# A change to a kernel

A Trainium2 kernel in Tile for eight cores. Each change is traced through the code before it is run; then its result is given, and at the end why.

## The inputs

From the reference program:

~~~python
kernel_name = 'mk_macaron_d1_jaxref_r8_3f96a9'
~~~

The reference program's inputs, by name, type and shape, before any split over the cores:

~~~text
L0_attn_x: bfloat16 [2, 1024, 128]
L0_attn_W_in: bfloat16 [128, 128]
L0_attn_W_k: bfloat16 [256, 128]
L0_attn_W_v: bfloat16 [256, 128]
L0_attn_W_q: bfloat16 [256, 128]
L0_attn_W_beta: bfloat16 [256, 128]
L0_attn_b_beta: bfloat16 [8, 32]
L0_attn_W_out: bfloat16 [128, 256]
L0_ffn_centroids: bfloat16 [64, 128]
L0_ffn_expert_biases: bfloat16 [64]
L0_ffn_Ws_up: bfloat16 [128, 64]
L0_ffn_Ws_down: bfloat16 [64, 128]
L0_ffn_W_up: bfloat16 [64, 128, 64]
L0_ffn_W_down: bfloat16 [64, 64, 128]
~~~

## The kernel

This version passes the check below.

~~~python
import contextlib
from concourse import mybir
import concourse.bass as bass
from concourse.masks import make_identity
F32 = mybir.dt.float32
BF = mybir.dt.bfloat16
AF = mybir.ActivationFunctionType
OP = mybir.AluOpType
AX = mybir.AxisListType
D = 128
E = 64
NP = E // 2
TOK = 256
HALO = 64
GS = 16
W = HALO - GS
DECAY = 0.85
L = 32
C = TOK // L
T = TOK + HALO
NS = W + L
SEAM = 1.5 * 2.0 ** -7
def input_shard_spec():
    return {}
class Ctx:
    pass
def load_consts(g):
    nc, cp = g.nc, g.cp
    ins = g.ins
    g.eps = cp.tile([128, 1], F32, name="eps")
    nc.vector.memset(g.eps[:], 1e-5)
    g.junk = cp.tile([128, 1], F32, name="junk")
    g.identf = cp.tile([128, 128], F32, name="identf")
    make_identity(nc, g.identf[:])
    g.ident = cp.tile([128, 128], BF, name="ident")
    nc.vector.tensor_copy(g.ident[:], g.identf[:])
    preload(g, AF.Sqrt, g.eps)
def preload(g, func, after):
    g.nc.scalar.activation(g.junk[:1], after[:1, :1], func, scale=0.0)
def load_weights(g):
    nc, cp, ins = g.nc, g.cp, g.ins
    g.wup = cp.tile([128, E, 64], BF, name="wup")
    g.wdn = cp.tile([128, 2, NP // 2, D], BF, name="wdn")
    g.cent = cp.tile([64, D], BF, name="cent")
    g.brep = cp.tile([128, E], BF, name="brep")
    g.wsup = cp.tile([128, 128], BF, name="wsup")
    g.wsdn = cp.tile([128, D], BF, name="wsdn")
    def up(eng, lo, hi):
        eng.dma_start(out=g.wup[:, lo:hi, :], in_=ins["L0_ffn_W_up"][lo:hi, :, :].rearrange("e d f -> d e f"))
    def down(eng, a, lo, hi):
        src = ins["L0_ffn_W_down"][32 * a:32 * a + 32, :, :].rearrange("e (i r) d -> (e i) r d", i=4)
        eng.dma_start(out=g.wdn[:, a, lo:hi, :], in_=src[:, lo:hi, :])
    nc.gpsimd.memset(g.wsup[:, 64:], 0.0)
    nc.gpsimd.memset(g.wsdn[64:], 0.0)
    nc.scalar.dma_start(out=g.cent[:], in_=ins["L0_ffn_centroids"][:, :])
    nc.scalar.dma_start(out=g.brep[:], in_=ins["L0_ffn_expert_biases"][:].unsqueeze(0).to_broadcast([128, E]))
    nc.scalar.dma_start(out=g.wsup[:, :64], in_=ins["L0_ffn_Ws_up"][:, :])
    up(nc.scalar, 0, 8)
    nc.gpsimd.dma_start(out=g.wsdn[:64], in_=ins["L0_ffn_Ws_down"][:, :])
    up(nc.sync, 8, 20)
    up(nc.sync, 20, 32)
    for r in (0, 8):
        down(nc.sync, 0, r, r + 8)
    up(nc.sync, 32, 48)
    up(nc.sync, 48, 64)
    for r in (0, 8):
        down(nc.sync, 1, r, r + 8)
def load_attention_weights(g):
    nc, cp, ins = g.nc, g.cp, g.ins
    g.wnat = {}
    for n, ch in (("W_in", 1), ("W_k", 2), ("W_q", 2), ("W_v", 2), ("W_beta", 2)):
        t = cp.tile([128, ch, D], BF, name="nat_" + n)
        nc.sync.dma_start(out=t[:], in_=ins["L0_attn_" + n][:, :].rearrange("(c p) d -> p c d", p=128))
        g.wnat[n] = t
    g.wonat = cp.tile([128, 256], BF, name="nat_wo")
    nc.sync.dma_start(out=g.wonat[:], in_=ins["L0_attn_W_out"][:, :])
    g.bb = cp.tile([1, 256], BF, name="bb")
    nc.sync.dma_start(out=g.bb[:], in_=ins["L0_attn_b_beta"][:, :].rearrange("h n -> (h n)").unsqueeze(0))
def build_consts(g):
    nc, cp = g.nc, g.cp
    t = g.irep0 = cp.tile([128, 32], F32, name="irep0")
    nc.vector.tensor_reduce(t[:], g.identf[:].rearrange("p (u i) -> p i u", u=4), axis=AX.X, op=OP.add)
    g.irep = cp.tile([128, 4, 32], BF, name="irep")
    nc.vector.tensor_copy(g.irep[:], t[:].unsqueeze(1).to_broadcast([128, 4, 32]))
def build_masks(g):
    nc, cp = g.nc, g.cp
    t2 = cp.tile([128, 4], F32, name="cmask0")
    nc.vector.tensor_reduce(t2[:], g.identf[:].rearrange("p (a c x) -> p c a x", a=4, c=4), axis=AX.XY, op=OP.add)
    g.cmask = cp.tile([128, 4, 32], BF, name="cmask")
    nc.vector.tensor_copy(g.cmask[:], t2[:].unsqueeze(2).to_broadcast([128, 4, 32]))
def build_key_masks(g):
    nc, cp = g.nc, g.cp
    g.ksc = cp.tile([128, 1], F32, name="ksc")
    nc.vector.tensor_reduce(g.ksc[:], g.identf[:].rearrange("p (b x) -> p b x", x=8)[:, :, 0:4], axis=AX.XY, op=OP.add,
                            negate=True)
    g.kmask = cp.tile([128, 4, 32], BF, name="kmask")
    nc.vector.tensor_scalar(g.kmask[:], g.cmask[:], g.ksc[:], None, op0=OP.mult)
def build_rest(g):
    nc, cp = g.nc, g.cp
    g.bones = cp.tile([128, 128], BF, name="bones")
    nc.gpsimd.memset(g.bones[:], 0.0)
    for u in range(4):
        nc.gpsimd.memset(g.bones[32 * u:32 * u + 32, 32 * u:32 * u + 32], 1.0)
    g.bonesf = cp.tile([128, 128], F32, name="bonesf")
    nc.gpsimd.tensor_copy(g.bonesf[:], g.bones[:])
    g.onesf = cp.tile([128, 128], F32, name="onesf")
    nc.gpsimd.memset(g.onesf[:], 1.0)
    g.ones = cp.tile([1, 128], BF, name="ones")
    nc.gpsimd.memset(g.ones[:], 1.0)
    hmt = cp.tile([128, 8], F32, name="hmt")
    nc.gpsimd.memset(hmt[:], 1.0)
    nc.gpsimd.memset(hmt[:, 0:8:4], 0.0)
    g.hm = cp.tile([128, 1], F32, name="hm")
    pv = nc.gpsimd.partition_id()
    nc.gpsimd.tensor_copy(g.hm[:], hmt[:, bass.ds(pv, 1)])
    rk = cp.tile([128, 32], F32, name="rk")
    for i in range(32):
        nc.gpsimd.memset(rk[:, i:i + 1], -DECAY ** (GS - 1 - i) if i < GS else 0.0)
    nc.gpsimd.tensor_tensor(rk[:], rk[:], g.irep0[:], op=OP.mult)
    g.rk = rk
def build_weights(g):
    g.gw = g.cp.tile([128, 1], F32, name="gw")
    g.nc.vector.tensor_reduce(g.gw[:], g.rk[:], axis=AX.X, op=OP.add)
def alloc_scan(g):
    nc, cp = g.nc, g.cp
    NB, G = T // L, C // 2
    def zeroed(shape, name, eng):
        t = cp.tile(shape, BF, name=name)
        dims = "abcde"[:len(shape) - 1]
        eng.memset(t[:].rearrange("p %s -> p (%s)" % (" ".join(dims), " ".join(dims))).bitcast(F32), 0.0)
        return t
    g.KQ = zeroed([128, L, NB, 2, 8], "KQ", nc.gpsimd)
    g.VT = zeroed([128, L, NB, 2, 8], "VT", nc.gpsimd)
    g.DR = [[zeroed([128, 128], "DR%d_%d" % (q, k), nc.gpsimd) for k in range(3)] for q in range(G)]
    g.DH = [zeroed([128, L + 1, 128], "DH%d" % q, nc.gpsimd) for q in range(G)]
    g.xstart = [cp.tile([128, 128], BF, name="xst%d" % q) for q in range(G)]
    g.xend = [cp.tile([128, 128], BF, name="xen%d" % q) for q in range(G)]
def transpose_weight(g, bank, n):
    src = g.wnat[n]
    ch = src.shape[1]
    t = g.wT[n] = g.cp.tile([128, ch * 128], BF, name="T_" + n)
    p = bank(BF)
    for c in range(ch):
        g.nc.tensor.transpose(p[:, c * 128:c * 128 + 128], src[:, c, :], g.ident[:])
    yield 1
    g.nc.vector.tensor_copy(t[:], p[:, :ch * 128])
def transpose_w_out(g, bank):
    nc, cp = g.nc, g.cp
    wrep = cp.tile([128, 4, 2, 2, 32], BF, name="wrep")
    g.worep = cp.tile([128, 4, D], BF, name="worep")
    for c in range(2):
        yield 1
        nc.vector.tensor_copy(wrep[:, :, c], g.wonat[:].rearrange("p (h u i) -> p u h i", h=2, u=4))
        yield 1
    for h in range(0, 4, 2):
        p = bank(BF)
        for k in range(2):
            nc.tensor.transpose(p[:, k * 128:k * 128 + 128], wrep[:, h + k].rearrange("p c h i -> p (c h i)"), g.ident[:])
        yield 1
        nc.vector.tensor_copy(g.worep[:, h:h + 2, :].rearrange("p h d -> p (h d)"), p[:, :256])
        yield 1
def later(fn, *args):
    yield 1
    fn(*args)
def ln_stats(g, sb, xt, sizes):
    nc = g.nc
    k = len(sizes)
    mv = sb.tile([128, k, 2], F32, name="ln_mv", tag="ln_mv", bufs=1)
    rs = sb.tile([128, k], F32, name="ln_rs", tag="ln_rs", bufs=1)
    if min(sizes) < 128:
        nc.vector.memset(mv[:], 1.0)
    sts = [sb.tile([128, 6], F32, name="ln_st") for _ in sizes]
    for i, n in enumerate(sizes):
        nc.vector.bn_stats(sts[i][:n], xt[i][:n])
    for i, n in enumerate(sizes):
        nc.vector.bn_aggr(mv[:n, i, :], sts[i][:n])
    nc.scalar.activation(rs[:], mv[:, :, 1], AF.Sqrt, bias=g.eps[:])
    preload(g, AF.Silu, rs)
    ri = sb.tile([128, k], F32, name="ln_ri", tag="ln_ri", bufs=1)
    nc.vector.reciprocal(ri[:], rs[:])
    return mv, ri
def layernorm(g, sb, xt, sizes, outs):
    mv, ri = ln_stats(g, sb, xt, sizes)
    for i, n in enumerate(sizes):
        g.nc.vector.tensor_scalar(outs[i][:n], xt[i][:n], mv[:n, i, 0:1], ri[:n, i:i + 1], op0=OP.subtract, op1=OP.mult)
def ffn(g, src, dst, sizes, tagp, then=None, mid={}, ph_bufs=2, ahead=4, warm=0, ordered=False):
    nc, tc = g.nc, g.tc
    offs = [sum(sizes[:i]) for i in range(len(sizes))]
    tiles = list(enumerate(sizes))
    TT = sum(sizes)
    wide = len(sizes) > 2
    with tc.sbuf_pool(name=tagp + "sb", bufs=1) as sb1, tc.sbuf_pool(name=tagp + "wk", bufs=3) as sb, \
            tc.psum_pool(name=tagp + "py", bufs=1) as py, tc.psum_pool(name=tagp + "pw", bufs=1) as pw, \
            tc.psum_pool(name=tagp + "ph", bufs=ph_bufs) as p1, \
            contextlib.nullcontext() if ordered else tc.manual_schedule(engines={
                mybir.EngineType.PE, mybir.EngineType.DVE, mybir.EngineType.Activation}):
        def bank(dt=F32):
            return pw.tile([128, 512 if dt == F32 else 1024], dt, name="wb", tag="wb", bufs=3)
        if wide:
            yT = py.tile([128, TT], F32, name="yT")
        else:
            ys = [py.tile([128, D], F32, name="y%d" % i) for i in range(len(sizes))]
        def junk(n):
            for _ in range(n):
                nc.tensor.matmul((yT if wide else ys[0])[:, :128], lhsT=g.ident[:], rhs=g.ident[:], start=True, stop=True)
        xdt, idt = (BF, g.ident) if wide else (F32, g.identf)
        xT = sb1.tile([128, TT], F32, name="xT")
        xnT = sb1.tile([128, TT], BF, name="xnT")
        cwT = sb1.tile([128, 2, TT], BF, name="cwT")
        s2 = sb1.tile([128, len(sizes)], F32, name="s2")
        nc.vector.memset(s2[:], 1.0)
        pt = bank(xdt)
        for i, n in tiles:
            nc.tensor.transpose(pt[:, offs[i]:offs[i] + n], src[i][:n], idt[:n, :n])
        nc.scalar.copy(xT[:], pt[:, :TT])
        pa = bank()
        for i, n in tiles:
            nc.tensor.matmul(pa[:n, E * i:E * i + E], lhsT=xT[:, offs[i]:offs[i] + n], rhs=g.centT[:], start=True, stop=True)
        junk(warm)
        mv, ri = ln_stats(g, sb, src, sizes)
        xns = [sb1.tile([128, D], BF, name="xn%d" % i) for i in range(len(sizes))]
        for i, n in tiles:
            nc.vector.tensor_scalar(xns[i][:n], src[i][:n], mv[:n, i, 0:1], ri[:n, i:i + 1], op0=OP.subtract, op1=OP.mult)
        hri = sb1.tile([128, len(sizes)], F32, name="hri")
        nc.vector.tensor_scalar(hri[:], ri[:], 0.5, None, op0=OP.mult)
        pt = bank(BF)
        for i, n in tiles:
            nc.tensor.transpose(pt[:, offs[i]:offs[i] + n], xns[i][:n], g.ident[:n, :n])
        nc.scalar.copy(xnT[:], pt[:, :TT])
        bis, ths = [], []
        for i, n in tiles:
            bi = sb.tile([128, E], F32, name="bi")
            nc.vector.scalar_tensor_tensor(bi[:n], pa[:n, E * i:E * i + E], ri[:n, i:i + 1], g.brep[:n], op0=OP.mult, op1=OP.add)
            bis.append(bi)
        for i, n in tiles:
            th = sb.tile([128, E], F32, name="th")
            nc.scalar.activation(th[:n], pa[:n, E * i:E * i + E], AF.Tanh, scale=hri[:n, i:i + 1])
            ths.append(th)
        m8s, rps, mks, w2s = ([sb.tile([128, k], F32, name=nm) for _ in sizes]
                              for nm, k in (("m8", 8), ("rp", E), ("mk", E), ("w2", E)))
        for i, n in tiles:
            nc.vector.max(m8s[i][:n], bis[i][:n])
        for i, n in tiles:
            nc.vector.match_replace(out=rps[i][:n], in_to_replace=m8s[i][:n], in_values=bis[i][:n], imm_value=-3.0e38)
        for i, n in tiles:
            nc.vector.tensor_tensor(mks[i][:n], rps[i][:n], bis[i][:n], op=OP.not_equal)
        for i, n in tiles:
            nc.vector.scalar_tensor_tensor(w2s[i][:n], ths[i][:n], 1.0, mks[i][:n], op0=OP.add, op1=OP.mult, accum_out=s2[:n, i:i + 1])
        r2 = sb.tile([128, len(sizes)], F32, name="r2", bufs=1)
        nc.vector.tensor_scalar(r2[:], s2[:], 2e-8, None, op0=OP.add)
        nc.vector.reciprocal(r2[:], r2[:])
        def expert_weights(a, wait=False):
            cws = []
            if wait:
                yield 1
            for i, n in tiles:
                cw = sb.tile([128, 32, 4], BF, name="cw")
                nc.vector.tensor_scalar(cw[:n], w2s[i][:n, 32 * a:32 * a + 32].unsqueeze(2).to_broadcast([n, 32, 4]),
                                        r2[:n, i:i + 1], None, op0=OP.mult)
                cws.append(cw)
            yield 1
            pc = bank(BF)
            for i, n in tiles:
                nc.tensor.transpose(pc[:, offs[i]:offs[i] + n], cws[i][:n].rearrange("p e i -> p (e i)"), g.ident[:n, :n])
            yield 1
            nc.vector.tensor_copy(cwT[:, a, :], pc[:, :TT])
        def down(w, hw, start, stop):
            if wide:
                nc.tensor.matmul(yT[:], lhsT=w, rhs=hw, start=start, stop=stop)
            else:
                for i, n in tiles:
                    nc.tensor.matmul(ys[i][:n], lhsT=hw[:, offs[i]:offs[i] + n], rhs=w, start=start, stop=stop)
        groups = list(range(-2, NP, 2))
        hs = {}
        def first(p):
            ph = p1.tile([128, 2, 512 if wide else TT], F32, name="ph", tag="ph")
            k = 1 if p < 0 else 2
            for c in range(k):
                a, r = divmod(p + c, NP // 2)
                w = g.wsup[:] if p < 0 else g.wup[:, 32 * a:32 * a + 32, :].rearrange("d e (i r) -> d (e i) r", i=4)[:, :, r]
                nc.tensor.matmul(ph[:, c, :TT], lhsT=w, rhs=xnT[:], start=True, stop=True)
            h = hs[p] = sb1.tile([128, k, TT], BF, name="h%d" % p)
            nc.scalar.activation(h[:], ph[:, :k, :TT], AF.Silu)
        def second(p):
            if p < 0:
                down(g.wsdn[:], hs[p][:, 0], True, False)
                return
            a, r = divmod(p, NP // 2)
            hw = sb.tile([128, 2, TT], BF, name="hw")
            nc.vector.tensor_tensor(hw[:], hs[p][:], cwT[:, a, :].unsqueeze(1).to_broadcast([128, 2, TT]), op=OP.mult)
            for c in range(2):
                down(g.wdn[:, a, r + c, :], hw[:, c], False, p + c == NP - 1)
        side = []
        for k in range(len(groups) + ahead):
            if k in mid:
                side.append(mid[k](bank))
            if k == ahead + 2:
                side.append(expert_weights(1, True))
            if k < len(groups):
                first(groups[k])
            if k == ahead - 1:
                for _ in expert_weights(0):
                    pass
            side = [x for x in side if next(x, None) is not None]
            if k >= ahead:
                second(groups[k - ahead])
            side = [x for x in side if next(x, None) is not None]
        if then:
            preload(g, then, hs[groups[-1]][:, 0])
        if wide:
            ysb = sb1.tile([128, TT], F32, name="ysb")
            nc.vector.tensor_copy(ysb[:], yT[:])
            ys = [bank()[:, :D] for _ in sizes]
            for i, n in tiles:
                nc.tensor.transpose(ys[i][:n], ysb[:, offs[i]:offs[i] + n], g.identf[:])
        for i, n in tiles:
            nc.vector.scalar_tensor_tensor(dst[i][:n], ys[i][:n], 0.5, src[i][:n], op0=OP.mult, op1=OP.add)
def warm_up(g, bank, n):
    for _ in range(n):
        g.nc.tensor.matmul(bank[:], lhsT=g.ident[:], rhs=g.wup[:, 0:8, :].rearrange("p e f -> p (e f)"), start=True, stop=True)
def attention(g, xt, sizes):
    nc, tc = g.nc, g.tc
    offs = [sum(sizes[:i]) for i in range(len(sizes))]
    NB = T // L
    G = C // 2
    with tc.sbuf_pool(name="at", bufs=1) as a1, tc.sbuf_pool(name="atw", bufs=2) as aw:
        KQ, VT, DH, DR = g.KQ, g.VT, g.DH, g.DR
        brep = a1.tile([128, L, NB, 64], BF, name="betarep")
        KN2 = a1.tile([128, NS, 128], BF, name="KN2")
        xnT = a1.tile([128, T], BF, name="axnT")
        xpT = a1.tile([128, 1 + T + L - 1], BF, name="axpT")
        xps = a1.tile([128, L, NB], BF, name="axps")
        nc.gpsimd.memset(xpT[:], 0.0)
        xp = xpT[:, 1:1 + T]
        bd = nc.dram_tensor("beta_d", [4, T, 64], BF)
        AHEAD = 8
        def window(t, s):
            b, r = divmod(s, L)
            return t[:, r, b:b + C, :, :].rearrange("p c h x -> p (c h x)")
        with tc.psum_pool(name="ap0", bufs=8) as p0:
            def bank(dt=F32):
                return p0.tile([128, 512 if dt == F32 else 1024], dt, name="bk", tag="bk")
            xns = [aw.tile([128, D], BF, name="axn%d" % i, bufs=1) for i in range(len(sizes))]
            layernorm(g, aw, xt, sizes, xns)
            px = bank()
            for i, n in enumerate(sizes):
                o = offs[i]
                pt = bank(BF)
                nc.tensor.transpose(pt[:, :n], xns[i][:n], g.ident[:n, :n])
                nc.vector.tensor_copy(xnT[:, o:o + n] if i == 0 else xnT[:, HALO + i - 1:T:2], pt[:, :n])
            nc.tensor.matmul(px[:, :T], lhsT=g.wT["W_in"][:], rhs=xnT[:], start=True, stop=True)
            nc.scalar.activation(xp[:, :HALO], px[:, :HALO], AF.Silu, scale=g.hm[:])
            nc.scalar.activation(xp[:, HALO:], px[:, HALO:T], AF.Silu)
            nc.vector.tensor_copy(xps[:].rearrange("p s b -> p b s"), xpT[:, 1 + GS:1 + GS + T].rearrange("p (b s) -> p b s", s=L))
            cs = [slice(hh * 128, hh * 128 + 128) for hh in range(2)]
            ss = aw.tile([128, 3, 8], F32, name="ss", bufs=1)
            nc.gpsimd.memset(ss[:], 1.0)
            order = tc.manual_schedule(engines={mybir.EngineType.PE, mybir.EngineType.DVE, mybir.EngineType.Activation,
                                                mybir.EngineType.Pool})
            order.__enter__()
            pk = [bank() for _ in sizes]
            kt = [aw.tile([128, 256], BF, name="kt%d" % i, bufs=1) for i in range(len(sizes))]
            for i, n in enumerate(sizes):
                nc.tensor.matmul(pk[i][:n, :256], lhsT=xp[:, offs[i]:offs[i] + n], rhs=g.wT["W_k"][:], start=True, stop=True)
                sq = aw.tile([128, 256], F32, name="sq", bufs=3)
                nc.scalar.activation(sq[:n], pk[i][:n, :256], AF.Square)
                nc.vector.tensor_reduce(ss[:n, i, :], sq[:n].rearrange("p (h j) -> p h j", h=8), axis=AX.X, op=OP.add)
            preload(g, AF.Sqrt, sq)
            rn = aw.tile([128, 3, 8], F32, name="rn", bufs=1)
            nc.scalar.activation(rn[:], ss[:], AF.Sqrt)
            preload(g, AF.Silu, rn[:, 0])
            def blocks(dst, src, eng, us=range(4)):
                for u in us:
                    r = slice(32 * u, 32 * u + 32)
                    eng(dst(u)[r].rearrange("p s b -> p b s"), src[r].rearrange("p (b s) -> p b s", s=L))
            act, dve, pool = nc.scalar.copy, nc.vector.tensor_copy, nc.gpsimd.tensor_copy
            pvs = []
            for hh in range(2):
                pv = bank()
                nc.tensor.matmul(pv[:, :T], lhsT=g.wT["W_v"][:, cs[hh]], rhs=xpT[:, 1 + GS:1 + GS + T], start=True, stop=True)
                pvs.append(pv[:, :T])
            xf = xps[:].rearrange("p s b -> p (s b)")
            pbs = []
            for o in range(0, T, 128):
                n = min(128, T - o)
                pb = bank()
                nc.tensor.matmul(pb[:n, :256], lhsT=g.ones[:, :n], rhs=g.bb[:], start=True, stop=False)
                nc.tensor.matmul(pb[:n, :256], lhsT=xf[:, o:o + n], rhs=g.wT["W_beta"][:], start=False, stop=True)
                pbs.append((o, n, pb))
            def v_blocks(hh, eng, us):
                blocks(lambda u: VT[:, :, :, hh, u], pvs[hh], eng, us)
            vs = aw.tile([128, T], BF, name="vs", bufs=1)
            nc.vector.tensor_copy(vs[:], pvs[0])
            blocks(lambda u: VT[:, :, :, 0, u], vs[:], pool)
            v_blocks(1, dve, (0,))
            ra = aw.tile([128, 3, 8], F32, name="ra", bufs=1)
            nc.vector.tensor_scalar(ra[:], rn[:], -1.0, -1e-6, op0=OP.mult, op1=OP.add)
            nc.vector.reciprocal(ra[:], ra[:])
            for i, n in enumerate(sizes):
                nc.vector.tensor_tensor(kt[i][:n].rearrange("p (h j) -> p h j", h=8), pk[i][:n, :256].rearrange("p (h j) -> p h j", h=8),
                                        ra[:n, i, :].unsqueeze(2).to_broadcast([n, 8, 32]), op=OP.mult)
            pkT = [bank(BF) for _ in range(2)]
            for hh in range(2):
                nc.tensor.transpose(pkT[hh][:, T:T + GS], DR[0][0][:GS, :], g.ident[:GS, :GS])
            for i, n in enumerate(sizes):
                for hh in range(2):
                    nc.tensor.transpose(pkT[hh][:, offs[i]:offs[i] + n], kt[i][:n, cs[hh]], g.ident[:n, :n])
            for o, n, pb in pbs:
                tb = aw.tile([128, 256], F32, name="tb", bufs=3)
                nc.scalar.activation(tb[:n], pb[:n, :256], AF.Tanh, scale=0.5)
                bt = aw.tile([128, 4, 2, 32], BF, name="bt", bufs=3)
                nc.vector.tensor_scalar(bt[:n].rearrange("p u h i -> p h u i"), tb[:n].rearrange("p (h u i) -> p h u i", h=2, u=4),
                                        0.5, 0.5, op0=OP.mult, op1=OP.add)
                nc.sync.dma_start(out=bd[:, o:o + n, :].rearrange("u t x -> t u x"), in_=bt[:n].rearrange("p u h i -> p u (h i)"))
                bl = brep[:].rearrange("p s b x -> p (s b) x")
                for lo, hi in ((0, 10), (10, 40), (40, 128)) if o == 0 else ((o, o + n),):
                    src = bd[:, lo:hi, :].rearrange("u t x -> u (t x)").unsqueeze(1).to_broadcast([4, 32, (hi - lo) * 64])
                    nc.sync.dma_start(out=bl[:, lo:hi, :].rearrange("p t x -> p (t x)"), in_=src)
            pgv = []
            for i, n in enumerate(sizes):
                pv = bank()
                nc.tensor.matmul(pv[:n, :256], lhsT=xp[:, offs[i]:offs[i] + n], rhs=g.wT["W_v"][:], start=True, stop=True)
                pgv.append(pv)
            v_blocks(1, act, (3,))
            gv = []
            for i, n in enumerate(sizes):
                t = aw.tile([128, 256], BF, name="gv%d" % i, bufs=1)
                nc.scalar.activation(t[:n], pgv[i][:n, :256], AF.Copy, scale=g.gw[:n])
                gv.append(t)
            for hh in range(2):
                blocks(lambda u: KQ[:, :, :, hh, u], pkT[hh][:, GS:GS + T], dve)
            pkf = bank()
            for hh in range(2):
                pq = bank()
                nc.tensor.matmul(pq[:, :T], lhsT=g.wT["W_q"][:, cs[hh]], rhs=xpT[:, GS:GS + T], start=True, stop=True)
                blocks(lambda u: KQ[:, :, :, hh, 4 + u], pq[:, :T], act)
            v_blocks(1, dve, (1, 2))
            X0 = a1.tile([128, G, 2, 2, 32], BF, name="X0")
            X = [X0[:, q].rearrange("p c h i -> p (c h i)") for q in range(G)]
            warm_up(g, pkf, 3)
            for row, cs_ in enumerate(((0, 2, 6), (1, 3, 7), (4,), (5,))):
                pg = bank()
                for k, c in enumerate(cs_):
                    tok = L * c
                    i = 0 if tok < HALO else 1 + (tok - HALO) // 128
                    r = slice(tok - offs[i], tok - offs[i] + 32)
                    for h in range(8):
                        hh, u = divmod(h, 4)
                        nc.tensor.matmul(pg[32 * u:32 * u + 32, 64 * k + 32 * hh:64 * k + 32 * hh + 32], lhsT=kt[i][r, 32 * h:32 * h + 32],
                                         rhs=gv[i][r, 32 * h:32 * h + 32], start=True, stop=True)
                for k, n in ((0, 2), (2, 1)) if len(cs_) == 3 else ((0, 1),):
                    q, cl = divmod(cs_[k], 2)
                    nc.scalar.copy(X0[:, q:q + n, cl].rearrange("p q h i -> p q (h i)"),
                                   pg[:, 64 * k:64 * (k + n)].rearrange("p (q x) -> p q x", q=n))
            warm_up(g, pkf, 3)
            pkn = pkf[:].bitcast(BF)
            for s in range(AHEAD):
                nc.tensor.transpose(pkn[:, s * 128:s * 128 + 128], window(KQ, s), g.ident[:])
            for s, n, eng in ((0, 4, dve), (4, 4, dve)):
                eng(KN2[:, s:s + n, :].rearrange("p s x -> p (s x)"), pkn[:, s * 128:(s + n) * 128])
            order.__exit__(None, None, None)
        cell = a1.tile([128, 2, 4, C, L], BF, name="cell")
        xstart, xend = g.xstart, g.xend
        with tc.psum_pool(name="pu", bufs=1) as pu, tc.psum_pool(name="pr", bufs=3) as pr, \
                tc.psum_pool(name="pm", bufs=1) as pm, tc.sbuf_pool(name="xs", bufs=2) as xs:
            def kn_transpose(s0, n):
                pk = pm.tile([128, n, 128], BF, name="pkn", tag="pm")
                for s in range(s0, s0 + n):
                    nc.tensor.transpose(pk[:, s - s0, :], window(KQ, s), g.ident[:])
                return s0, n, pk
            def kn_evacuate(s0, n, pk):
                if s0 < W:
                    nc.scalar.copy(KN2[:, s0:s0 + n, :], pk[:])
                else:
                    nc.scalar.activation(KN2[:, s0:s0 + n, :], pk[:], AF.Copy, scale=g.ksc[:])
            def cell_tile():
                return pm.tile([128, 8, C, 2, 4], F32, name="pto", tag="pm")
            def cell_mm(pt, s0, lo, hi):
                for s in range(s0 + lo, s0 + hi):
                    for q in range(G):
                        idq = g.ident[:, 32 * q:32 * q + 32].rearrange("p (a x) -> p a x", x=8)[:, :, 4:8]
                        nc.tensor.matmul(pt[:, s - s0, 2 * q:2 * q + 2].rearrange("p c h u -> p (c h u)"),
                                         lhsT=DH[q][:, s + 1, :], rhs=idq, start=True, stop=True)
            def cell_act(s0, n, pt):
                sil = aw.tile([128, n, C, 2, 4], BF, name="sil")
                nc.scalar.activation(sil[:].rearrange("p s c h u -> p (s c h u)"), pt[:].rearrange("p s c h u -> p (s c h u)"), AF.Silu)
                for hh in range(2):
                    nc.vector.tensor_tensor(cell[:, hh, :, :, s0:s0 + n].rearrange("p u c s -> p s c u"),
                                            pt[:, :, :, hh, :], sil[:, :, :, hh, :], op=OP.mult)
            cells, done = {}, (0, 0)
            Rt, bst, dlt = {}, {}, {}
            def v_mm(s, q):
                R = pr.tile([128, 128], F32, name="R", tag="R")
                Rt[s, q] = R
                if s < NS:
                    nc.tensor.matmul(R[:], lhsT=window(VT, s), rhs=g.irep[:].rearrange("p c i -> p (c i)"),
                                     start=True, stop=False)
            def front(s, q):
                rows = slice(32 * q, 32 * q + 32)
                R = Rt.pop((s, q))
                nc.tensor.matmul(R[:], lhsT=window(KQ, s), rhs=X[q], start=s == NS, stop=True)
                if s < NS:
                    bs = xs.tile([128, 2, 64], BF, name="bs%d" % q)
                    b, r = divmod(s, L)
                    (nc.gpsimd if q % 2 == 0 else nc.vector).tensor_tensor(
                        bs[:], X[q].rearrange("p (c x) -> p c x", c=2), brep[:, r, b + 2 * q:b + 2 * q + 2, :], op=OP.mult)
                    bst[s, q] = bs
                dl = DH[q][:, s - W, :] if s >= W else DR[q][s % 3][:]
                nc.vector.tensor_tensor(dl[rows], R[rows, :], (g.cmask if s >= W else g.kmask)[rows].rearrange("p c i -> p (c i)"), op=OP.mult)
                dlt[s, q] = dl
            Ut = {}
            def back_b(s, q):
                if s == NS:
                    return
                bs = bst.pop((s, q))
                U = pu.tile([128, 128], F32, name="U%d" % q)
                nc.tensor.matmul(U[:], lhsT=g.ident[:], rhs=bs[:].rearrange("p c x -> p (c x)"), start=True, stop=False)
                Ut[s, q] = U
            def back(s, q):
                dl = dlt.pop((s, q))
                if s == NS:
                    return
                U = Ut.pop((s, q))
                nc.tensor.matmul(U[:], lhsT=KN2[:, s, :], rhs=dl, start=False, stop=True)
                xn = xstart[q] if s == W - 1 else xend[q] if s == NS - 1 else xs.tile([128, 128], BF, name="X%d" % q)
                nc.scalar.activation(xn[:], U[:], AF.Tanh)
                X[q] = xn[:]
            ticks = [(s, q) for s in range(NS + 1) for q in range(G)]
            with tc.manual_schedule(engines={mybir.EngineType.PE, mybir.EngineType.DVE, mybir.EngineType.Activation,
                                             mybir.EngineType.Pool}):
                v_mm(*ticks[0])
                for n in range(len(ticks) + 2):
                    q = n % G
                    prev = ticks[n - 2] if n >= 2 else None
                    if q == 0 and n < len(ticks):
                        front(*ticks[n])
                    if prev:
                        back_b(*prev)
                    kn = q == 3 and n // G + AHEAD < NS
                    if kn:
                        kn = kn_transpose(n // G + AHEAD, 1)
                    if prev and q >= 2:
                        back(*prev)
                    if kn:
                        kn_evacuate(*kn)
                    if q > 0 and n < len(ticks):
                        front(*ticks[n])
                    if prev and q < 2:
                        back(*prev)
                    if n + 1 < len(ticks):
                        v_mm(*ticks[n + 1])
                    m = n - G * (NS - AHEAD + 1)
                    if m >= 0 and m % 2 == 0:
                        blk, part = divmod(m // 2, 8)
                        if 8 * blk + part + W < n // G - 1:
                            if part == 0:
                                cells[blk] = cell_tile()
                            cell_mm(cells[blk], 8 * blk, part, part + 1)
                            done = blk, part + 1
                            if part == 7:
                                cell_act(8 * blk, 8, cells[blk])
            blk, part = done
            while blk < L // 8:
                if part == 0:
                    cells[blk] = cell_tile()
                if part < 8:
                    cell_mm(cells[blk], 8 * blk, part, 8)
                    cell_act(8 * blk, 8, cells[blk])
                blk, part = blk + 1, 0
        with tc.psum_pool(name="pyo", bufs=1) as pyo:
            for tt in range(2):
                yo = pyo.tile([128, D], F32, name="yo%d" % tt)
                for h in range(8):
                    hh, u = divmod(h, 4)
                    nc.tensor.matmul(yo[:], lhsT=cell[:, hh, u].rearrange("p c s -> p (c s)")[:, tt:TOK:2],
                                     rhs=g.worep[:, u, :], start=h == 0, stop=h == 7)
                nc.vector.tensor_tensor(xt[1 + tt][:], xt[1 + tt][:], yo[:], op=OP.add)
def seam_errors(g, ends):
    nc, sb = g.nc, g.cp
    gp = nc.gpsimd
    end = sb.tile([128, 8, 64], F32, name="end")
    dif = sb.tile([128, 8, 64], F32, name="dif")
    pp = gp.partition_id()
    for q in range(4):
        n = 2 if q < 3 else 1
        gp.tensor_copy(end[:, 2 * q + 1:2 * q + 1 + n, :].rearrange("p a f -> p (a f)"), g.xend[q][:, :64 * n])
    gp.tensor_scalar(end[:, 0], ends[:, bass.ds((pp + 7) % 8, 1), :].rearrange("p a f -> p (a f)"), g.hm[:], None, op0=OP.mult)
    for q in range(4):
        gp.tensor_tensor(dif[:, 2 * q:2 * q + 2].rearrange("p a f -> p (a f)"), g.xstart[q][:],
                         end[:, 2 * q:2 * q + 2].rearrange("p a f -> p (a f)"), op=OP.subtract)
    gp.tensor_tensor(dif[:], dif[:], dif[:], op=OP.mult)
    gp.tensor_scalar(end[:], end[:], SEAM, None, op0=OP.mult)
    gp.tensor_tensor(end[:], end[:], end[:], op=OP.mult)
    gp.tensor_tensor(dif[:], dif[:], end[:], op=OP.subtract)
    v = dif[:].rearrange("p c (h i) -> p (c h) i", h=2)
    k = 16
    while k:
        gp.tensor_tensor(v[:, :, 0:k], v[:, :, 0:k], v[:, :, k:2 * k], op=OP.add)
        k //= 2
    return v[:, :, 0]
def seam_flag(g, bank, dsum, flag):
    nc, sb = g.nc, g.cp
    pe = bank()
    nc.tensor.matmul(pe[:, :16], lhsT=g.bonesf[:], rhs=dsum, start=True, stop=True)
    yield 1
    worst = sb.tile([128, 1], F32, name="worst")
    nc.vector.tensor_reduce(worst[:], pe[:, :16], axis=AX.X, op=OP.max)
    over = sb.tile([128, 1], F32, name="over")
    nc.vector.tensor_scalar(over[:], worst[:], 0.0, None, op0=OP.is_gt)
    yield 1
    pe = bank()
    nc.tensor.matmul(pe[:, :1], lhsT=g.onesf[:], rhs=over[:], start=True, stop=True)
    yield 1
    nc.vector.tensor_scalar(flag, pe[:, :1], 0.5, None, op0=OP.is_gt)
def sequential(g, of):
    nc, tc, ins = g.nc, g.tc, g.ins
    NT, H = 2048, 256
    xf = ins["L0_attn_x"][:, :, :].rearrange("b t d -> (b t) d")
    x1d = nc.dram_tensor("x1_d", [NT, D], F32)
    kqd = nc.dram_tensor("kq_d", [NT, 2, H], F32)
    with tc.sbuf_pool(name="sqs", bufs=1) as sp:
        vb = sp.tile([128, 2, 2, NT], F32, name="vb")
        sqT = sp.tile([128, 2, NT], F32, name="sqT")
        S = sp.tile([128, 4, 32], F32, name="S")
        woT = sp.tile([128, 2, D], F32, name="woT")
        bbc = sp.tile([128, 2], F32, name="bbc")
        wof = sp.tile([128, 256], F32, name="wof")
        nc.vector.tensor_copy(wof[:], g.wonat[:])
        with tc.psum_pool(name="sq0", bufs=2) as ps:
            for hh in range(2):
                p = ps.tile([128, 128], F32, name="pwo")
                nc.tensor.transpose(p[:], wof[:, hh * 128:hh * 128 + 128], g.identf[:])
                nc.vector.tensor_copy(woT[:, hh, :], p[:])
                pb = ps.tile([128, 1], F32, name="pbb")
                nc.tensor.matmul(pb[:], lhsT=g.bb[:, hh * 128:hh * 128 + 128], rhs=g.ones[:, :1], start=True, stop=True)
                nc.vector.tensor_scalar(bbc[:, hh:hh + 1], pb[:], 0.5, None, op0=OP.mult)
        def load(sb, src, r, dt):
            ts = []
            for i in range(2):
                t = sb.tile([128, D], F32, name="lx%d" % i)
                if dt == F32:
                    nc.sync.dma_start(out=t[:], in_=src[bass.ds(r * 256 + 128 * i, 128), :])
                else:
                    b = sb.tile([128, D], dt, name="lb%d" % i)
                    nc.sync.dma_start(out=b[:], in_=src[bass.ds(r * 256 + 128 * i, 128), :])
                    nc.vector.tensor_copy(t[:], b[:])
                ts.append(t)
            return ts
        with tc.For_i(0, 8, 1) as r, tc.sbuf_pool(name="sq1", bufs=1) as sb:
            xt = load(sb, xf, r, BF)
            ffn(g, xt, xt, [128, 128], "s1")
            for i in range(2):
                nc.sync.dma_start(out=x1d[bass.ds(r * 256 + 128 * i, 128), :], in_=xt[i][:])
            xns = [sb.tile([128, D], BF, name="sxn%d" % i) for i in range(2)]
            layernorm(g, sb, xt, [128, 128], xns)
            xnT = sb.tile([128, 256], BF, name="sxnT")
            xpT = sb.tile([128, 256], BF, name="sxpT")
            with tc.psum_pool(name="sq1p", bufs=1) as ps:
                for i in range(2):
                    pt = ps.tile([128, 128], BF, name="spt")
                    nc.tensor.transpose(pt[:], xns[i][:], g.ident[:])
                    nc.vector.tensor_copy(xnT[:, 128 * i:128 * i + 128], pt[:])
                px = ps.tile([128, 256], F32, name="spx")
                nc.tensor.matmul(px[:], lhsT=g.wT["W_in"][:], rhs=xnT[:], start=True, stop=True)
                nc.scalar.activation(xpT[:], px[:], AF.Silu)
                for hh in range(2):
                    cs = slice(hh * 128, hh * 128 + 128)
                    pv = ps.tile([128, 256], F32, name="spv")
                    nc.tensor.matmul(pv[:], lhsT=g.wT["W_v"][:, cs], rhs=xpT[:], start=True, stop=True)
                    nc.vector.tensor_copy(vb[:, 0, hh, bass.ds(r * 256, 256)], pv[:])
                    pb = ps.tile([128, 256], F32, name="spb")
                    nc.tensor.matmul(pb[:], lhsT=g.wT["W_beta"][:, cs], rhs=xpT[:], start=True, stop=True)
                    th = sb.tile([128, 256], F32, name="sth%d" % hh)
                    nc.scalar.activation(th[:], pb[:], AF.Tanh, scale=0.5, bias=bbc[:, hh:hh + 1])
                    nc.vector.tensor_scalar(vb[:, 1, hh, bass.ds(r * 256, 256)], th[:], 0.5, 0.5, op0=OP.mult, op1=OP.add)
                for i in range(2):
                    kq = sb.tile([128, 2, H], F32, name="skq%d" % i)
                    pk = ps.tile([128, 256], F32, name="spk")
                    nc.tensor.matmul(pk[:], lhsT=xpT[:, 128 * i:128 * i + 128], rhs=g.wT["W_k"][:], start=True, stop=True)
                    ksq = sb.tile([128, 256], F32, name="sksq%d" % i)
                    nc.scalar.activation(ksq[:], pk[:], AF.Square)
                    nr = sb.tile([128, 8], F32, name="snr%d" % i)
                    nc.vector.tensor_reduce(nr[:], ksq[:].rearrange("p (h j) -> p h j", h=8), axis=AX.X, op=OP.add)
                    nc.scalar.activation(nr[:], nr[:], AF.Sqrt)
                    nc.vector.tensor_scalar(nr[:], nr[:], 1e-6, None, op0=OP.add)
                    nc.vector.reciprocal(nr[:], nr[:])
                    nc.vector.tensor_tensor(kq[:, 0, :].rearrange("p (u h j) -> p h u j", u=4, h=2),
                                            pk[:].rearrange("p (h u j) -> p h u j", u=4, h=2),
                                            nr[:].rearrange("p (h u) -> p h u", h=2).unsqueeze(3).to_broadcast([128, 2, 4, 32]), op=OP.mult)
                    pq = ps.tile([128, 256], F32, name="spq")
                    nc.tensor.matmul(pq[:], lhsT=xpT[:, 128 * i:128 * i + 128], rhs=g.wT["W_q"][:], start=True, stop=True)
                    nc.vector.tensor_copy(kq[:, 1, :].rearrange("p (u h j) -> p h u j", u=4, h=2),
                                          pq[:].rearrange("p (h u j) -> p h u j", u=4, h=2))
                    nc.sync.dma_start(out=kqd[bass.ds(r * 256 + 128 * i, 128), :, :], in_=kq[:])
        nc.vector.memset(S[:], 0.0)
        TB = 16
        with tc.For_i(0, 1024, TB) as t0, tc.sbuf_pool(name="sq2", bufs=1) as sb, tc.sbuf_pool(name="sq3", bufs=2) as wk:
            KQ = sb.tile([128, 2, TB, 2, 2, 32], F32, name="sKQ")
            for u in range(4):
                for b in range(2):
                    for w in range(2):
                        src = kqd[bass.ds(t0 + b * 1024, TB), w, :].rearrange("t (u x) -> t u x", u=4)[:, u, :]
                        nc.sync.dma_start(out=KQ[32 * u:32 * u + 32, b, :, w].rearrange("p t h j -> p t (h j)"),
                                          in_=src.unsqueeze(0).to_broadcast([32, TB, 64]))
            vbl = sb.tile([128, 2, TB, 2, 2], F32, name="vbl")
            for w in range(2):
                for b in range(2):
                    for hh in range(2):
                        nc.vector.tensor_copy(vbl[:, w, :, b, hh], vb[:, w, hh, bass.ds(t0 + b * 1024, TB)])
            sq = sb.tile([128, TB, 4], F32, name="ssq")
            for t in range(TB):
                kn, q = (KQ[:, :, t, w, :, :] for w in range(2))
                v, be = (vbl[:, w, t, :, :].rearrange("p b h -> p (b h)") for w in range(2))
                m = wk.tile([128, 4, 32], F32, name="sm")
                m4 = m[:].rearrange("p (b h) j -> p b h j", b=2)
                S4 = S[:].rearrange("p (b h) j -> p b h j", b=2)
                nc.vector.tensor_tensor(m4, S4, kn, op=OP.mult)
                dl = wk.tile([128, 4], F32, name="sdl")
                nc.vector.tensor_reduce(dl[:], m[:], axis=AX.X, op=OP.add)
                nc.vector.tensor_tensor(dl[:], v, dl[:], op=OP.subtract)
                nc.vector.tensor_tensor(m4, kn, dl[:].rearrange("p (b h) -> p b h", b=2).unsqueeze(3).to_broadcast([128, 2, 2, 32]), op=OP.mult)
                nc.vector.tensor_tensor(S[:], S[:], be.unsqueeze(2).to_broadcast([128, 4, 32]), op=OP.mult)
                nc.vector.tensor_tensor(S[:], S[:], m[:], op=OP.add)
                nc.scalar.activation(S[:], S[:], AF.Tanh)
                m2 = wk.tile([128, 4, 32], F32, name="sm2")
                nc.vector.tensor_tensor(m2[:].rearrange("p (b h) j -> p b h j", b=2), S4, q, op=OP.mult)
                nc.vector.tensor_reduce(sq[:, t, :], m2[:], axis=AX.X, op=OP.add)
            for b in range(2):
                for hh in range(2):
                    nc.vector.tensor_copy(sqT[:, hh, bass.ds(t0 + b * 1024, TB)], sq[:, :, 2 * b + hh])
        with tc.For_i(0, 8, 1) as r, tc.sbuf_pool(name="sq4", bufs=1) as sb:
            xt = load(sb, x1d, r, F32)
            ce = sb.tile([128, 2, 256], F32, name="sce")
            for hh in range(2):
                nc.scalar.activation(ce[:, hh, :], sqT[:, hh, bass.ds(r * 256, 256)], AF.Silu)
                nc.vector.tensor_tensor(ce[:, hh, :], ce[:, hh, :], sqT[:, hh, bass.ds(r * 256, 256)], op=OP.mult)
            with tc.psum_pool(name="sq4p", bufs=1) as ps:
                for i in range(2):
                    yo = ps.tile([128, D], F32, name="syo%d" % i)
                    for hh in range(2):
                        nc.tensor.matmul(yo[:], lhsT=ce[:, hh, 128 * i:128 * i + 128], rhs=woT[:, hh, :], start=hh == 0, stop=hh == 1)
                    nc.vector.tensor_tensor(xt[i][:], xt[i][:], yo[:], op=OP.add)
            ffn(g, xt, xt, [128, 128], "s2")
            for i in range(2):
                o = sb.tile([128, D], BF, name="so%d" % i)
                nc.vector.tensor_copy(o[:], xt[i][:])
                nc.sync.dma_start(out=of[bass.ds(r * 256 + 128 * i, 128), :], in_=o[:])
def kernel(tc, ins, outs):
    nc = tc.nc
    g = Ctx()
    g.nc, g.tc, g.ins = nc, tc, ins
    out = outs[0]
    with tc.sbuf_pool(name="const", bufs=1) as cp:
        g.cp = cp
        pid = nc.sync.partition_id()
        xf = ins["L0_attn_x"][:, :, :].rearrange("b t d -> (b t) d")
        xb0 = cp.tile([128, D], BF, name="xb0")
        xb1 = cp.tile([128, 2, D], BF, name="xb1")
        xb = [xb0[:], xb1[:, 0, :], xb1[:, 1, :]]
        hoff = ((pid + 7) % 8) * TOK + TOK - HALO
        nc.sync.dma_start(out=xb1[:], in_=xf[bass.ds(pid * 256, 256), :].rearrange("(p t) d -> p t d", t=2))
        nc.sync.dma_start(out=xb0[:HALO], in_=xf[bass.ds(hoff, HALO), :])
        order = tc.manual_schedule(engines={mybir.EngineType.PE, mybir.EngineType.DVE, mybir.EngineType.Activation,
                                            mybir.EngineType.Pool})
        order.__enter__()
        load_consts(g)
        load_weights(g)
        sizes = [HALO, 128, 128]
        xt = [cp.tile([128, D], F32, name="xt%d" % i) for i in range(3)]
        g.centT = cp.tile([128, E], F32, name="centT")
        with tc.psum_pool(name="pw", bufs=1) as ps:
            cm = cp.tile([64, 1], F32, name="cm")
            nc.vector.tensor_reduce(cm[:], g.cent[:], axis=AX.X, op=OP.add, negate=True)
            centc = cp.tile([64, D], F32, name="centc")
            nc.vector.tensor_scalar(cm[:], cm[:], 1.0 / D, None, op0=OP.mult)
            nc.vector.tensor_scalar(centc[:], g.cent[:], cm[:], None, op0=OP.add)
            pcn = ps.tile([128, 64], F32, name="pcn", tag="tr")
            pj = ps.tile([128, 128], F32, name="pj")
            for _ in range(12):
                nc.tensor.matmul(pj[:], lhsT=g.ident[:], rhs=g.ident[:], start=True, stop=True)
            nc.tensor.transpose(pcn[:], centc[:], g.identf[:64, :64])
            nc.scalar.copy(g.centT[:], pcn[:])
        load_attention_weights(g)
        g.wT = {}
        mid = {5: lambda bank: later(build_consts, g), 6: lambda bank: later(build_masks, g),
               7: lambda bank: later(build_key_masks, g), 8: lambda bank: later(build_rest, g),
               9: lambda bank: later(alloc_scan, g), 18: lambda bank: later(build_weights, g),
               16: lambda bank: transpose_w_out(g, bank)}
        for k, n in zip((11, 12, 13, 14, 15), ("W_in", "W_k", "W_q", "W_v", "W_beta")):
            mid[k] = lambda bank, n=n: transpose_weight(g, bank, n)
        ffn(g, xb, xt, sizes, "f1", AF.Sqrt, mid, warm=4, ordered=True)
        order.__exit__(None, None, None)
        attention(g, xt, sizes)
        every = cp.tile([128, 8, 2 * D + 8], BF, name="every")
        ends = cp.tile([128, 8, 64], BF, name="ends")
        with tc.collective(replica_groups=[list(range(8))], shared_outs=[every[:], ends[:]], sems=2) as cc:
            recv, recv2 = cc.sems
            cc.remote_dma_broadcast_einops(ends[:], g.xend[3][:, 64:], remote_sem=recv2, repeat="R p f -> S p R f")
            mine = cp.tile([128, 2 * D + 8], BF, name="mine")
            nc.gpsimd.memset(mine[:, 2 * D:], 0.0)
            cc.wait_inc(recv2, 16, acquire=[ends[:]])
            dsum = seam_errors(g, ends)
            ffn(g, xt[1:], [mine[:, i * D:(i + 1) * D] for i in range(2)], sizes[1:], "f2",
                mid={13: lambda bank: seam_flag(g, bank, dsum, mine[:, 2 * D:2 * D + 1])}, ph_bufs=3, ahead=5, warm=10)
            cc.remote_dma_broadcast_einops(every[:], mine[:], remote_sem=recv, repeat="R p f -> S p R f")
            cc.wait_inc(recv, 16, acquire=[every[:]])
        of = out[:, :, :].rearrange("b t d -> (b t) d")
        nc.sync.dma_start(out=of.rearrange("(r p t) d -> p r (t d)", r=8, t=2), in_=every[:, :, :2 * D])
        redo = cp.tile([1, 1], mybir.dt.int32, name="redo")
        nc.vector.tensor_reduce(redo[:], every[:1, :, 2 * D:2 * D + 1], axis=AX.XY, op=OP.max)
        with tc.If(nc.values_load(redo[:], min_val=0, max_val=1) > 0):
            sequential(g, of)
~~~

## The check

Each version is built for the chip and then run in the instruction-level simulator with its race detector on. The run must end, and the outputs must be finite and agree with the reference within bounds. A version can fail by a data race, a semaphore race, a deadlock, NaN or inf, wrong values, a read of memory that it has not written, or a refusal by the build. The simulator fills memory that was never written with NaN and refuses most reads of bytes that still belong to an earlier tile. Tile gives a tile its slot at its first write; tiles of one tag take their slots in the order in which the code first writes them, while other ready work may be reordered; a deadlock over slots is found when the kernel is built. The race detector takes semaphore waits and drains, with what follows from them, as order. Queue order serves between TensorE's matmuls and transposes, except in the row-tile case below; on another engine it does not order a compute instruction's write after an earlier compute instruction's read, whatever the distance. It also counts as data races, when nothing orders them, two engines on one PSUM bank and 32-partition quadrant, reads included; two matmuls from different row tiles of one tiling mode into one bank and quadrant; and two Pool instructions in which different Q7 cores both read or both write the same 16 partitions, the cores being counted from each operand's start partition. A wait on an engine's compute instruction covers its earlier compute instructions. Most reads of SBUF or PSUM bytes last written under another tensor's name are refused, padding included.

## Change 1, to the kernel above

~~~diff
--- before.py
+++ after.py
@@ -473,8 +473,8 @@
                     nc.scalar.copy(KN2[:, s0:s0 + n, :], pk[:])
                 else:
                     nc.scalar.activation(KN2[:, s0:s0 + n, :], pk[:], AF.Copy, scale=g.ksc[:])
-            def cell_tile():
-                return pm.tile([128, 8, C, 2, 4], F32, name="pto", tag="pm")
+            def cell_tile(pool=pm):
+                return pool.tile([128, 8, C, 2, 4], F32, name="pto", tag="pm")
             def cell_mm(pt, s0, lo, hi):
                 for s in range(s0 + lo, s0 + hi):
                     for q in range(G):
@@ -482,7 +482,7 @@
                         nc.tensor.matmul(pt[:, s - s0, 2 * q:2 * q + 2].rearrange("p c h u -> p (c h u)"),
                                          lhsT=DH[q][:, s + 1, :], rhs=idq, start=True, stop=True)
             def cell_act(s0, n, pt):
-                sil = aw.tile([128, n, C, 2, 4], BF, name="sil")
+                sil = g.sil = aw.tile([128, n, C, 2, 4], BF, name="sil")
                 nc.scalar.activation(sil[:].rearrange("p s c h u -> p (s c h u)"), pt[:].rearrange("p s c h u -> p (s c h u)"), AF.Silu)
                 for hh in range(2):
                     nc.vector.tensor_tensor(cell[:, hh, :, :, s0:s0 + n].rearrange("p u c s -> p s c u"),
@@ -552,21 +552,25 @@
                     m = n - G * (NS - AHEAD + 1)
                     if m >= 0 and m % 2 == 0:
                         blk, part = divmod(m // 2, 8)
-                        if 8 * blk + part + W < n // G - 1:
+                        if blk < 2 and 8 * blk + part + W < n // G - 1:
                             if part == 0:
                                 cells[blk] = cell_tile()
                             cell_mm(cells[blk], 8 * blk, part, part + 1)
                             done = blk, part + 1
-                            if part == 7:
-                                cell_act(8 * blk, 8, cells[blk])
-            blk, part = done
-            while blk < L // 8:
-                if part == 0:
-                    cells[blk] = cell_tile()
-                if part < 8:
-                    cell_mm(cells[blk], 8 * blk, part, 8)
-                    cell_act(8 * blk, 8, cells[blk])
-                blk, part = blk + 1, 0
+                            if part == 7 and n + G < len(ticks):
+                                cell_act(8 * blk, 8, cells.pop(blk))
+                blk, part = done
+                if blk in cells:
+                    if part < 8:
+                        cell_mm(cells[blk], 8 * blk, part, 8)
+                    cell_act(8 * blk, 8, cells.pop(blk))
+        with tc.psum_pool(name="pc", bufs=3) as pc, \
+                tc.manual_schedule(engines={mybir.EngineType.PE, mybir.EngineType.DVE, mybir.EngineType.Activation}):
+            for blk in range(blk + 1, L // 8):
+                pt = cell_tile(pc)
+                cell_mm(pt, 8 * blk, 0, 8)
+                cell_act(8 * blk, 8, pt)
+            preload(g, AF.Sqrt, g.sil[:, 0, 0, 0])
         with tc.psum_pool(name="pyo", bufs=1) as pyo:
             for tt in range(2):
                 yo = pyo.tile([128, D], F32, name="yo%d" % tt)
~~~

### Trace

1. Diff, in order.
 - `cell_tile(pool=pm)` takes its PSUM pool as an argument; tag "pm" and shape `[128, 8, C, 2, 4]` are unchanged.
 - `cell_act` keeps its last `sil` tile (pool `aw`, bufs=2) in `g.sil`.
 - The tick loop takes only `blk < 2`, pops a finished block, and acts only if `n + G < len(ticks)`.
 - After the loop, still inside the manual schedule, an unfinished or unacted block is completed.
 - A new PSUM pool "pc" (bufs=3) and a manual schedule of PE, DVE and Activation handle the remaining blocks. They run after `pu`, `pr`, `pm` and `xs` close and end with `preload(g, AF.Sqrt, g.sil[:, 0, 0, 0])`.

2. Constants: W=48, L=32, NS=80, G=4, C=8, AHEAD=8. `ticks` has 81*4 = 324 entries, so n runs 0 to 325. `m = n - 4*73 = n - 292`. Even m gives m//2 = 0..16.
 - First trip: n=292 gives blk 0, part 0, and the test 48 < 73-1 = 72 holds.
 - Middle trip: n=306 gives m=14, blk 0, part 7; 55 < 75 holds and `done` = (0, 8). `306 + 4 < 324`, so `cell_act(0, 8, cells.pop(0))` runs.
 - Next: n=308 gives blk 1, part 0, and 56 < 76 holds.
 - Last trip of blk 1: n=322 gives m=30, part 7; 63 < 79 holds and `done` = (1, 8). `326 < 324` is false, so there is no act and `cells[1]` stays.
 - n=324 gives m=32, blk 2, which `blk < 2` rejects. `blk` is then 2, but `done` is untouched.

3. Is blk 1 lost or acted twice? `blk, part = done` restores (1, 8). `if blk in cells` is true, `part < 8` is false, and `cell_act(8, 8, cells.pop(1))` runs once. All eight parts were multiplied, so all 8*4*16 = 512 columns of the bank are written before the read. Block 0 was popped and acted earlier. Nothing is missing here.

4. Is the remaining range right? `range(blk + 1, L // 8)` is evaluated once with blk=1, giving 2 and 3. With s0 = 16 and 24, `cell_act` fills `cell[..., 16:24]` and `[..., 24:32]`. Together with 0:8 and 8:16 every column of `cell` is written before the `yo` matmuls read it.

5. Do the operands of `cell_mm` exist? It reads `DH[q][:, s + 1, :]`, index 1 to 32, inside the L+1 = 33 entries. Index 32 is written by `front(80, q)`, where `s - W` = 32. Those ticks are n=320..323, and `n < len(ticks)` admits them all. `front` writes only rows 32q to 32q+31, and `zeroed` memset the rest. For blk 1 the highest index, 16, comes from `front(64, q)`, well before n=322. Those reads have their writers, all under the same tensor names in `cp`.

6. Could the single "pm" slot deadlock? The last `pkn` satisfies `n // G + 8 < 80`, so it is n=287, evacuated in the same trip. Block 0 is first written at n=292. Block 1 is first written at n=308, and its slot waits on block 0's readers, issued at n=306 in the fixed order. Block 1's act comes after the loop and no later tile of `pm` is written. Each awaited release lies earlier in program order, so no cycle forms. Deferring that act holds up only `pm`; `R` and `U` have their own pools.

7. Does "pc" fit? `pu` has four names of one bank, `pr` three and `pm` one, eight in all. They close first, since the new `with` stands at the indentation of the old pool statement. A `pto` tile is 8*8*2*4*4 = 2048 bytes, one bank, and three buffers make three banks. Only two tiles are requested, so neither waits on the other.

8. Banks of "pc" can overlie `U0`, `U1`, `U2` or others. Is the first PE write ordered after the Tanh read of U? The last such read is `back(79, q)`, issued by n=321. The accesses are tracked and semaphores generated from them, as for a slot handed on. PE writing block 3 while ScalarE or VectorE reads block 2 uses another bank, so no collision arises. Inside `cell_act` the VectorE multiply reads `sil`, so its PSUM read follows ScalarE's.

9. Does `start=True` hurt a neighbour? The PSUM page of the Trainium skill says it clears bits of the whole bank, not data. Each product here is a lone group with `start=True, stop=True`, so nothing accumulates and the clearing is harmless.

10. `sil` slots: blocks 0 to 3 use two slots. Block 2's `sil` waits for block 0's multiplies, block 3's for block 1's. Both were issued earlier, in the loop or its tail. Only the last tile is kept alive by the preload, and no fifth tile is written, so the extended lifetime blocks nothing.

11. The preload: `g.sil[:, 0, 0, 0]` has shape [128, 4], and `after[:1, :1]` is [1, 1] BF in SBUF. ScalarE wrote it in block 3's Silu. The read is same-engine, and its dependency is tracked through the tile. `scale=0.0` gives Sqrt(0) = 0 for finite data, and `g.junk` feeds no result. `aw` is still open. An F32 output from a BF input is legal for an ACTIVATE. The next Sqrt is `ln_stats` of "f2"; table choice alters no value, since a load precedes every activation that needs one.

12. Nested schedules? The first `manual_schedule` sits inside the pool `with`, and both have ended before the second begins. The second has exited before `pyo`. Exit order is schedule first, then pool, as in `ffn`. Pool is left out, but the block issues no Pool instruction.

13. Names: the parameter `pool` shadows the outer `pool = nc.gpsimd.tensor_copy` only inside `cell_tile`. The default `pm` is bound when the function is defined, inside the open pool, and the later calls pass `pc` explicitly. No call reaches the closed `pm`.

14. `pyo` then needs two banks, possibly those of "pc". Its matmuls read `cell`, written by the VectorE multiplies that also are the last readers of `pt`, so data order and bank release agree. The closing of `xs` before the last `cell_mm` matters little: those products read `DH` and `g.ident` in `cp`, and no SBUF pool opens in between.

15. Weighing: no fault was found. The riskiest new access is the PE write of block 2 into a bank of the closed pools; the tracked release after `back(79, q)` closes it. The riskiest index, the hand-over at n=322, is closed by `if blk in cells`. Some doubt stays over builder rules for a tile kept on `g` and back-to-back manual schedules. The forecast is a pass.

Verdict before the run: it passes the check (chance of passing: 90 in 100).

### Result

The version passed the check.

## Why change 1 passed

A near version read memory that it had not written, or went out of bounds:

~~~text
concourse.bass_interp.WorkerFailure: Worker process crashed during simulation: 1 (exit code 1), 2 (exit code 1), 3 (exit code 1), 4 (exit code 1), 5 (exit code 1), 6 (exit code 1), 7 (exit code 1), 8 (exit code 1)
Worker 1 raised RuntimeError: Attempt to read data for sbuf tensor cell_880 (id: 185) accessed memory that's partially uninitialized
(The other workers' errors are in this exception's `raised`, and on stderr.)
~~~

From that version to this one:

~~~diff
--- before.py
+++ after.py
@@ -553,5 +553,5 @@
                     if m >= 0 and m % 2 == 0:
                         blk, part = divmod(m // 2, 8)
-                        if 8 * blk + part + W < n // G - 1:
+                        if blk < 2 and 8 * blk + part + W < n // G - 1:
                             if part == 0:
                                 cells[blk] = cell_tile()
~~~

It could most easily have broken in the hand-over of block 1 from the tick loop to the code after it. At n=322, m=30, so block 1 gets its part 7 and `done` becomes (1, 8). `n + G < len(ticks)` is 326 < 324, false, so its `cell_act` is left to the tail. At n=324, m=32 and `divmod(16, 8)` is (2, 0); the remaining test, 64 < 80, would hold. `blk < 2` stops it, `done` stays (1, 8), and `if blk in cells` acts on block 1. The last loop then does blocks 2 and 3, so all 32 steps of `cell` are written.

The near version lacks `blk < 2`. By the code, n=324 makes `cells[2]` and sets `done` to (2, 1). The tail completes block 2, `range(3, 4)` adds block 3, and `cells[1]` is never acted on. `cell[:, :, :, :, 8:16]` stays unwritten. The `yo` matmuls read every step, which is likely the read behind "sbuf tensor cell_880 ... partially uninitialized"; the message names the tensor, not the instruction. The deciding rule is the check's: memory must be written before it is read. The indices come from the code.

The trace in hindsight. Steps 2 and 3 decided it: n=324 is rejected, `done` stays (1, 8), and block 1 is acted once. Step 4 adds the full coverage of `cell`. The result settles, for the simulator and builder, the doubts left in step 15 over a tile kept on `g` and successive manual schedules. Step 8 rests on tracked release between closed and new PSUM pools; the run agrees but proves nothing about the chip.

To carry over. When a finishing step moves from inside a loop to a tail that handles only the block named by a "last done" variable, run the final trips by hand and check that no later block can overwrite that variable while an earlier block is still pending.
